# A change to a kernel

A Trainium2 kernel in raw Bass. Each change is traced through the code before it is run; then its result is given, and at the end why.

## The inputs

From the reference program:

~~~python
kernel_name = 'mk_hybrid_d1_jaxref_r8_54b01c'
~~~

The reference program's inputs, by name, type and shape:

~~~text
L0_attn_a_x: float32 [16, 256, 128]
L0_attn_a_Wq: float32 [128, 128]
L0_attn_a_bq: float32 [128]
L0_attn_a_Wk: float32 [128, 128]
L0_attn_a_bk: float32 [128]
L0_attn_a_Wv: float32 [128, 128]
L0_attn_a_bv: float32 [128]
L0_attn_a_Wo: float32 [128, 128]
L0_attn_a_bo: float32 [128]
L0_attn_b_w_attn: float32 [128, 384]
L0_attn_b_b_attn: float32 [384]
L0_attn_b_w_proj: float32 [128, 128]
L0_attn_b_b_proj: float32 [128]
L0_ffn_w_gate: int32 [384, 128]
L0_ffn_w_up: int32 [384, 128]
L0_ffn_w_down: int32 [128, 384]
~~~

## The kernel

This version passes the check below. Parts that the changes do not touch are left out, as marked.

~~~python
from contextlib import ExitStack
import concourse.bass as bass
from concourse import mybir
import numpy as np
F32 = mybir.dt.float32
BF16 = mybir.dt.bfloat16
F32R = mybir.dt.float32r
I32 = mybir.dt.int32
ALU = mybir.AluOpType
ACT = mybir.ActivationFunctionType
AX = mybir.AxisListType
B, T, D, H = 16, 256, 128, 16
HD = D // H
P = 128
TT = T // P
HIDDEN = 384
NC_H = HIDDEN // P
EPS = 1e-5
SCALE = float(np.float32(1.0) / np.sqrt(np.float32(HD)))
STACKS = 4
PARTS = 3
STACK = PARTS * PARTS * HD
SHIFTED = STACK + PARTS
MASK_ROWS = 48
MASKED = SHIFTED + MASK_ROWS
REST = P - MASK_ROWS
NEG = -1.0e30
BISECTIONS = 28
W_SCALE = float(np.float32(1.0 / 127.0))
Q = 4
SEM = 16
ITEMS = 2 * B
V_ROW = 544
NEAR = 3
GROUPS = 3
WA = dict(q=0, qs=128, k=256, ks=384, bq=512, bqs=513, bk=514, bks=515, v=516, o=644, bvc=772, bo=900)
WA_COLS = 1028
WB = dict(q=0, k=128, v=256, o=384, bq=512, bk=513, bv=514, bvc=642, bo=770)
WB_COLS = 898
CC = dict(ident=0, cos=128, sin=384, invk=640, seg=896)
CC_COLS = 1152
CO = dict(mask=0, maskT=128, key_rows=256, query_rows=512)
CO_COLS = 768
ONCE = dict(set_v=-14, ones=-7, wb=6, masks=8, wf=12, sum_bias=20, fold_bias=22, cast_masks=24, cast_weights=40)
X_REST = {1: (3, 5), 11: (5, 8), 27: (8, 12), 43: (12, 16)}
SPARE = {-16: 34, -10: 60}
SPARE_SCORES = 4
SPARE_END = 29
def x_piece(n):
    return sum(first <= n for first, end in X_REST.values()) - 1
class Places:
    pass
def allocate(nc, ctx):
    m = Places()
    def sb(name, shape, dt=F32):
        return ctx.enter_context(nc.sbuf_tensor(name, shape, dt))
    m.x = sb("x", [P, B * TT, D])
    m.x2 = sb("x2", [P, B * TT, D])
    m.wa = sb("wa", [P, WA_COLS])
    m.wb = sb("wb", [P, WB_COLS])
    m.wf_int = m.x2[:, 0:3 * NC_H, :].rearrange("p c d -> p (c d)").bitcast(I32)
    m.co = m.x2[:, 3 * NC_H:3 * NC_H + CO_COLS // D, :].rearrange("p c d -> p (c d)")
    m.wf = sb("wf", [P, 3 * HIDDEN])
    m.w_gate_up = sb("w_gate_up", [P, 2 * HIDDEN], F32R)
    m.cc = sb("cc", [P, CC_COLS])
    m.ident_b = sb("ident_b", [P, P], BF16)
    m.mask_b = sb("mask_b", [P, P], BF16)
    m.maskT_b = sb("maskT_b", [P, P], BF16)
    m.neghalf = sb("neghalf", [P, 4])
    m.one_rows = sb("one_rows", [PARTS * H, T], BF16)
    m.zero_rows = sb("zero_rows", [PARTS * H, T], BF16)
    m.mask_rows = sb("mask_rows", [MASK_ROWS, 2, T], BF16)
    m.bias = sb("out_bias", [P, 2, D])
    m.bq_scaled = sb("bq_scaled", [P, 1])
    m.qs = [sb(f"q_stack{r}", [P, H, T], BF16) for r in range(STACKS)]
    m.ks = [sb(f"k_stack{r}", [P, H, T], BF16) for r in range(STACKS)]
    m.v = [sb(f"v_ext{r}", [P, TT, V_ROW]) for r in range(STACKS)]
    m.pt = sb("probs_t", [P, GROUPS, Q, 2 * T])
    m.a_stats = sb("a_bn_out", [P, TT, 6])
# ... lines 80 to 99 left out
    m.parts = sb("qk_parts", [P, PARTS, 2, T], BF16)
    m.nm = sb("neg_shift", [P, STACKS, H, TT])
    m.nm_rest = sb("neg_shift_rest", [P, H, TT])
    m.nm_parts = sb("neg_shift_parts", [P, TT, PARTS, H], BF16)
# ... lines 104 to 124 left out
    m.banks = ctx.enter_context(nc.psum_tensor("banks", [P, 8, 512], F32))
    m.passed = {e.engine: ctx.enter_context(nc.semaphore(f"passed_{n}"))
                for n, e in (("sp", nc.sync), ("pool", nc.gpsimd), ("dve", nc.vector), ("act", nc.scalar), ("pe", nc.tensor))}
    return m
def v_windows(v, tt):
    return v[:, tt, 0:32 * H].rearrange("p (h c) -> p h c", c=32)
def v_soft(v, tt, first):
    halves = v[:, tt, 0:528].rearrange("p (g x) -> p g x", g=2)[:, :, 0:256]
    return halves.rearrange("p g (e c) -> p g e c", c=32)[:, :, :, first:first + HD]
def v_plain(v, tt):
    groups = v[:, tt, 0:V_ROW].rearrange("p (g x) -> p g x", g=Q)[:, :, 0:128]
    return groups.rearrange("p g (i c) -> p g i c", c=32)[:, :, :, 0:HD]
def is_soft(n):
    return n < B
def wait(eng, s, value):
    if value > 0:
        eng.wait_ge(s, value)
FIRST_STEP = -32
LAST_STEP = 16 * (ITEMS - 1) + 96
AT = dict(a_bn=-29, a_aggr=-28, a_rstd=-27, a_norm=-24, xT=-23, q=-21, k=-18, v=-17,
# ... lines 145 to 151 left out
PLAIN = dict(a_bn=-30, a_norm=-25, v=-16, take_v=-14, store_k=-13, load_q=-13, shift_split_plain=20, shift=22,
             load_shift=23, load_rden=61, xb=67, f_aggr=72, up1=85, hid1=89, down=92)
LATE = ("xb", "proj", "residual", "f_bn", "f_aggr", "f_rstd", "f_norm", "fxT", "gu0", "gu1", "gu2", "up0", "up1", "up2",
        "hid0", "hid1", "hid2", "down", "f_residual", "store_x")
SECOND = dict(a_bn=-17, a_aggr=-17, a_rstd=-17, a_norm=-16, xT=-15, q=-14, cos_q=-14, sin_q=-14,
              k=-13, cos_k=-13, sin_k=-13, v=-10, take_v=-9, split_q=-13, split_k=-12, store_q=-7, load_q=-5,
              store_k=-5, load_k=-2)
def turn(n, what):
    if n == 1 and what in SECOND:
        return SECOND[what]
    nearer = min(16, 4 * (n - B + 1)) if n >= B and what in LATE else 0
    at = AT[what] if is_soft(n) else PLAIN.get(what, AT[what])
    return 16 * n + at - nearer
TURNS = {what: {turn(n, what): n for n in range(ITEMS)} for what in AT}
def due(step, what):
    return TURNS[what].get(step)
def spare_products(step):
    if step in SPARE:
        return SPARE[step]
    return SPARE_SCORES if 0 <= step < SPARE_END and not any(dense_uses(step)) else 0
DENSE_USES = ("q", "k", "v", "fxT", "shift", "gu0", "gu1", "gu2", "xT", "down", "proj")
DENSE_BANKS = (5, 6, 7)
def dense_uses(step):
    for use in DENSE_USES:
        n = due(step, use)
        if n is not None and (use != "k" or is_soft(n)):
            yield use, n
def number_dense_uses():
    order = [u for step in range(FIRST_STEP, LAST_STEP) for u in dense_uses(step)]
    return {u: divmod(i, len(DENSE_BANKS)) for i, u in enumerate(order)}
def q_steps(n):
    return 4 * min(n, B) + 3 * max(n - B, 0)
def wait_apart(m, eng, s, value):
    if not isinstance(value, int):
        eng.wait_ge(s, value)
        eng.sem_inc(m.passed[eng.engine], 1)
    elif value > 0:
        eng.wait_ge(s, value)
class Programs:
    pass
def general_programs(nc, ctx, m, io):
    def sem(name):
        return ctx.enter_context(nc.semaphore(f"g_{name}"))
# ... lines 195 to 232 left out
    q_image = nc.dram_tensor("g_q_image", [5, P, T], BF16, kind="Internal").ap()
    k_image = nc.dram_tensor("g_k_image", [PARTS, P, T], BF16, kind="Internal").ap()
# ... lines 235 to 247 left out
    qs, ks, v = m.qs[0], m.ks[0], m.v[0]
    USES = ("xT", "q", "v", "shift", "proj")
    def used(b, use):
        return b * len(USES) + USES.index(use)
    def tile(x, b, tt):
        return x[:, bass.ds(b * TT + tt, 1), :].rearrange("p o d -> p (o d)")
    def batches(eng, batch):
        batch(0)
        with eng.Fori(1, B) as b:
            batch(b)
    def sp_program(sp):
        def batch(b):
# ... lines 260 to 268 left out
            for rep in range(PARTS):
                rows = slice(rep * PARTS * HD, (rep + 1) * PARTS * HD)
                sp.dma_start(qs[rows, :, :], q_rows[rep * HD:(rep + PARTS) * HD]).then_inc(stack_loaded, SEM)
                sp.dma_start(ks[rows, :, :], k_rows[0:PARTS * HD]).then_inc(stack_loaded, SEM)
            wait_apart(m, sp, dense_free, used(b, "shift") + 1)
            sp.dma_start(qs[STACK:SHIFTED, :, :], m.nmT[:, :]).then_inc(shift_rows, SEM)
            wait_apart(m, sp, f_done, b + 1)
            sp.dma_start(out_d[:, bass.ds(b * TT, TT), :], m.x2[:, bass.ds(b * TT, TT), :]).then_inc(stored, SEM)
        batches(sp, batch)
        sp.wait_ge(stored, B * SEM)
    def pool_program(pool):
        def split(b, which):
            step, done, store, each = ((q_step, q_split, q_stored, 2 * SEM), (k_step, k_split, k_stored, SEM))[which]
            qk = m.qk[:, which, :]
            wait_apart(m, pool, dense_free, used(b, "q") + 1)
            wait_apart(m, pool, store, b * each)
            pool.tensor_copy(m.parts[:, 0, which, :], qk).then_inc(step, 1)
            wait_apart(m, pool, step, b * 3 + 1)
            pool.tensor_tensor(qk, qk, m.parts[:, 0, which, :], ALU.subtract).then_inc(step, 1)
            wait_apart(m, pool, step, b * 3 + 2)
            pool.tensor_copy(m.parts[:, 1, which, :], qk).then_inc(step, 1)
            wait_apart(m, pool, step, b * 3 + 3)
            pool.tensor_tensor(m.parts[:, 2, which, :], qk, m.parts[:, 1, which, :], ALU.subtract).then_inc(done, 1)
        def batch(b):
            wait_apart(m, pool, var_ready, b * TT + TT)
# ... lines 294 to 308 left out
            pool.tensor_tensor(out[2], m.nm_rest[:, :, :], out[1], ALU.subtract).then_inc(shift_split, 1)
            wait_apart(m, pool, dense_free, b * len(USES))
            for tt in range(TT):
                pool.tensor_tensor(m.xb[:, tt, :], tile(m.x, b, tt), w[:, at["bo"]:at["bo"] + D], ALU.add)\
# ... lines 313 to 318 left out
    def dve_program(dve):
# ... lines 320 to 366 left out
        def batch(b):
            for tt in range(TT):
                dve.bn_stats(m.a_stats[:, tt, :], tile(m.x, b, tt)).then_inc(ln_stats, 1)
            wait_apart(m, dve, ln_stats, b * TT + TT)
            for tt in range(TT):
# ... lines 372 to 391 left out
            dve.tensor_tensor(m.x2[:, bass.ds(b * TT, TT), :], dense[:, 0:TT * D].rearrange("p (q d) -> p q d", q=TT),
                              m.xb[:, :, :], ALU.add).then_inc(dense_free, 1)
            wait_apart(m, dve, dense_free, (b + 1) * len(USES))
            for tt in range(TT):
                dve.bn_stats(m.f_stats[:, tt, :], tile(m.x2, b, tt)).then_inc(f_stats, 1)
            wait_apart(m, dve, f_stats, b * TT + TT)
            for tt in range(TT):
# ... lines 399 to 434 left out
    def pe_program(pe):
        def batch(b):
# ... lines 437 to 452 left out
            for h in range(H):
                wait_apart(m, pe, reduced, b * H + (h - 1))
                scores = score_banks[:, h % 2, :]
                for qt in range(TT):
# ... lines 457 to 459 left out
                    ins = pe.matmul(scores[:, first + size - P:first + size], m.ident_b[:, :], m.mask_b[:, :],
                                    start=False, stop=True, skip_group_check=True)
                ins.then_inc(scores_ready, 1)
            wait_apart(m, pe, shift_split, b + 1)
            wait_apart(m, pe, dense_free, used(b, "shift"))
            for qt in range(TT):
                ins = pe.transpose(dense_b[0:PARTS * H, 0, qt * P:(qt + 1) * P],
                                   m.nm_parts[:, qt, :, :].rearrange("p s h -> p (s h)"), m.ident_b[:, :])
            ins.then_inc(dense_full, 1)
            wait_apart(m, pe, shift_rows, (b + 1) * SEM)
            for j in range(H):
                wait_apart(m, pe, probs_ready, b * H + (j - 1))
                shifted = shifted_banks[:, j % 2, :]
                for kt in range(TT):
                    first = kt * T
                    pe.matmul(shifted[:, first:first + T - kt * P], ks[0:SHIFTED, j, kt * P:(kt + 1) * P],
                              qs[0:SHIFTED, j, kt * P:T], start=True, stop=True)
                    ins = pe.matmul(shifted[:, first:first + P], m.ident_b[:, :], m.maskT_b[:, :],
                                    start=False, stop=True, skip_group_check=True)
                ins.then_inc(shifted_ready, 1)
                if j % Q == Q - 1:
# ... lines 481 to 484 left out
                    for kt in range(TT):
                        for i in range(Q):
                            ins = pe.matmul(out_bank[32 * i:32 * i + 32, kt * P:T], v_windows(v, kt)[:, Q * g + i, :],
                                            m.pt[:, g % 2, i, kt * T:(kt + 1) * T - kt * P],
                                            start=(g == 0 and kt == 0), stop=(kt == TT - 1), skip_group_check=True)
                    ins.then_inc(pv_done, 1)
            wait_apart(m, pe, ot_ready, b + 1)
# ... lines 492 to 514 left out
    programs.sp = sp_program
# ... lines 516 to 518 left out
    programs.pe = pe_program
    return programs
def main_phase(nc, ctx, m, io):
    def sem(name):
        return ctx.enter_context(nc.semaphore(name))
# ... lines 524 to 528 left out
    x_near_loaded = sem("x_near_loaded")
    x_rest_loaded = [sem(f"x_rest_loaded{i}") for i in range(len(X_REST))]
    masks_loaded = sem("masks_loaded")
    wf_loaded = sem("wf_loaded")
    wb_loaded = sem("wb_loaded")
    ones_set = sem("ones_set")
    mask_rows_cast = sem("mask_rows_cast")
    mask_rows_loaded = sem("mask_rows_loaded")
    ones_rows = sem("ones_rows")
    consts = sem("consts")
# ... lines 539 to 558 left out
    f_high = sem("f_high")
    full = [sem(f"dense_full{i}") for i in range(len(DENSE_BANKS))]
    freed = [sem(f"dense_freed{i}") for i in range(len(DENSE_BANKS))]
    q_step = sem("q_step")
    k_step = sem("k_step")
# ... lines 564 to 594 left out
    q_image = nc.dram_tensor("q_image", [5, P, T], BF16, kind="Internal").ap()
    k_image = nc.dram_tensor("k_image", [PARTS, P, T], BF16, kind="Internal").ap()
    o_image = nc.dram_tensor("o_image", [2, Q, 4, HD, T], F32, kind="Internal").ap()
    r_image = nc.dram_tensor("r_image", [H, T], F32, kind="Internal").ap()
# ... lines 599 to 609 left out
    def bank(use, n):
        return m.banks[:, DENSE_BANKS[place[use, n][1]], :]
    def wait_filled(eng, use, n):
        turn, i = place[use, n]
        eng.wait_ge(full[i], turn + 1)
    def wait_freed(eng, use, n):
        turn, i = place[use, n]
        eng.wait_ge(freed[i], turn + 1)
    def wait_for_turn(eng, use, n):
        turn, i = place[use, n]
        wait(eng, freed[i], turn)
    def fills(ins, use, n):
        ins.then_inc(full[place[use, n][1]], 1)
    def frees(ins, use, n):
        ins.then_inc(freed[place[use, n][1]], 1)
    def q_loads(n):
        return 3 * n + max(n - B, 0)
    def weights(n):
        return (m.wa, WA) if is_soft(n) else (m.wb, WB)
    def tiles(x, n):
        b = n % B
        return x[:, b * TT:(b + 1) * TT, :]
    def home(n):
        return m.x if is_soft(n) else m.x2
    general = general_programs(nc, ctx, m, io)
    with nc.Block() as block:
        @block.sync
        def _(sp):
            def store_q(n):
                sp.wait_ge(q_split, n + 1)
                wait(sp, q_loaded, q_loads(n) * SEM)
                sp.dma_start(q_image[0:3].rearrange("s p t -> p s t"), m.parts[:, :, 0, :]).then_inc(q_stored, SEM)
                sp.dma_start(q_image[3:5].rearrange("s p t -> p s t"), m.parts[:, 0:2, 0, :]).then_inc(q_stored, SEM)
            def store_k(n):
                sp.wait_ge(k_split, n + 1)
                wait(sp, k_loaded, n * (3 * SEM))
                sp.dma_start(k_image.rearrange("s p t -> p s t"), m.parts[:, :, 1, :]).then_inc(k_stored, SEM)
            def load_q(n):
                r = n % STACKS
                sp.wait_ge(q_stored, (n + 1) * (2 * SEM))
                wait(sp, shifted_ready, (n - STACKS + 1) * H)
                for rep in range(PARTS):
                    rows = slice(rep * PARTS * HD, (rep + 1) * PARTS * HD)
                    sp.dma_start(m.qs[r][rows, :, :], q_rows[rep * HD:(rep + PARTS) * HD]).then_inc(q_loaded, SEM)
                if not is_soft(n):
                    sp.dma_start(m.qs[r][STACK:SHIFTED, :, :], m.zero_rows[:, :]).then_inc(q_loaded, SEM)
            def load_mask_rows(r, which):
                stack = (m.ks, m.qs)[which][r]
                sp.wait_ge(mask_rows_cast, 2)
                src = m.mask_rows[:, which, :].rearrange("c (o t) -> c o t", o=1).broadcast_to((MASK_ROWS, H, T))
                sp.dma_start(stack[SHIFTED:MASKED, :, :], src).then_inc(mask_rows_loaded, SEM)
            def load_k(n):
                r = n % STACKS
                sp.wait_ge(k_stored, (n + 1) * SEM)
                wait(sp, shifted_ready, (n - STACKS + 1) * H)
                for rep in range(PARTS):
                    rows = slice(rep * PARTS * HD, (rep + 1) * PARTS * HD)
                    sp.dma_start(m.ks[r][rows, :, :], k_rows[0:PARTS * HD]).then_inc(k_loaded, SEM)
            def load_shift(n):
                wait_freed(sp, "shift", n)
                sp.dma_start(m.qs[n % STACKS][STACK:SHIFTED, :, :], m.nmT[:, :]).then_inc(shift_rows, SEM)
            def store_out(n):
                sp.wait_ge(ot_ready, n + 1)
                wait(sp, oc_loaded, n * (2 * SEM))
                wait(sp, den_loaded, n * (2 * SEM))
                for g in range(2):
                    sp.dma_start(o_image[g].rearrange("i c d t -> (i c d) t"), m.ot[:, g, :])\
                      .then_inc(ot_stored, SEM)
            def load_out(n):
                sp.wait_ge(ot_stored, (n + 1) * (2 * SEM))
                wait(sp, rden_ready, n)
                for c in range(2):
                    src = o_image[:, :, 2 + c, 0, :].rearrange("g i (s t) -> (g i) s t", t=32)
                    sp.dma_start(m.den[64 * c:64 * c + 64, :], src).then_inc(den_loaded, SEM)
                wait(sp, ocn_ready, n)
                for c in range(2):
                    src = o_image[:, :, c, :, :].rearrange("g i d t -> (g i) d t")
                    sp.dma_start(m.oc[64 * c:64 * c + 64, :], src).then_inc(oc_loaded, SEM)
            def store_rden(n):
                sp.wait_ge(rden_ready, n + 1)
                wait(sp, rden_loaded, n * SEM)
                sp.dma_start(r_image.rearrange("h (s t) -> (h s) t", t=32), m.rden_c[:, :]).then_inc(rden_stored, SEM)
            def load_rden(n):
                sp.wait_ge(rden_stored, (n + 1) * SEM)
                wait(sp, ocn_ready, n)
                src = r_image.rearrange("h (o t) -> h o t", o=1).broadcast_to((H, HD, T))
                sp.dma_start(m.rden[:, :], src).then_inc(rden_loaded, SEM)
            def store_x(n):
                wait_freed(sp, "down", n)
                sp.dma_start(tiles(out_d, n), tiles(m.x2, n)).then_inc(out_stored, SEM)
# ... lines 700 to 705 left out
            for step in range(FIRST_STEP, LAST_STEP):
                if step == ONCE["ones"]:
                    sp.wait_ge(ones_set, 2)
                    for r in range(STACKS):
                        sp.dma_start(m.ks[r][STACK:SHIFTED, :, :], m.one_rows[:, :]).then_inc(ones_rows, SEM)
                if step in X_REST:
                    first, end = X_REST[step]
                    sp.dma_start(m.x[:, first * TT:end * TT, :], x_d[:, first * TT:end * TT, :])\
                      .then_inc(x_rest_loaded[x_piece(first)], SEM)
                if step == ONCE["wb"]:
                    sp.dma_start(m.wb[:, :], io["wb"]).then_inc(wb_loaded, SEM)
# ... lines 717 to 741 left out
                n, j = divmod(step - 3 * H, H)
                if 0 <= n < 2 * STACKS and j == 9:
                    load_mask_rows(*divmod(n, 2))
            sp.wait_ge(flag_step, 3)
# ... lines 746 to 751 left out
        def _(pool):
            def rstd_a(n):
                pool.wait_ge(a_eps, n + 1)
                wait(pool, a_xhat, n * TT)
                pool.tensor_tensor(m.a_rstd[:, :], m.a_ve[:, :], m.neghalf[:, 0:TT], ALU.pow).then_inc(a_rstd, 1)
                pool.tensor_scalar(m.a_neg[:, :], m.a_mv[:, :, 0], -1.0, None, ALU.mult).then_inc(a_rstd, 1)
                pool.wait_ge(a_rstd, 2 * n + 2)
                pool.tensor_tensor(m.a_bias[:, :], m.a_neg[:, :], m.a_rstd[:, :], ALU.mult).then_inc(a_bias, 1)
            def rstd_f(n):
                pool.wait_ge(f_eps, n + 1)
                wait(pool, f_xhat, n * TT)
                pool.tensor_tensor(m.f_rstd[:, :], m.f_ve[:, :], m.neghalf[:, 0:TT], ALU.pow).then_inc(f_rstd, 1)
                pool.tensor_scalar(m.f_neg[:, :], m.f_mv[:, :, 0], -1.0, None, ALU.mult).then_inc(f_rstd, 1)
                pool.wait_ge(f_rstd, 2 * n + 2)
                pool.tensor_tensor(m.f_bias[:, :], m.f_neg[:, :], m.f_rstd[:, :], ALU.mult).then_inc(f_bias, 1)
            def split(n, which):
                step, done, stored, each = ((q_step, q_split, q_stored, 2 * SEM), (k_step, k_split, k_stored, SEM))[which]
                base = q_steps(n)
                qk = m.qk[:, which, :]
                high, middle, low = (m.parts[:, s, which, :] for s in range(PARTS))
                wait_freed(pool, "k" if which and is_soft(n) else "q", n)
                if is_soft(n):
                    pool.tensor_tensor(qk, m.tc[:, which, :], m.ts[:, which, :], ALU.add).then_inc(step, 1)
                    base += 1
                    pool.wait_ge(step, base)
# ... lines 777 to 784 left out
            def split_shift(n):
# ... lines 786 to 789 left out
                if n > 0:
                    wait_filled(pool, "shift", n - 1)
                nm = m.nm[:, n % STACKS, :, :]
                out = [m.nm_parts[:, :, s, :].rearrange("p q h -> p h q") for s in range(PARTS)]
                pool.tensor_copy(out[0], nm).then_inc(shift_step, 1)
# ... lines 795 to 800 left out
            def note_excess(n):
                pool.wait_ge(tau_step, (n - B) * 3 + 3)
                pool.tensor_tensor(m.excess[:, n - B, :, :], m.z8[:, n % 2, :, :, 7], m.nm[:, n % STACKS, :, :], ALU.add)\
                    .then_inc(excess_ready, 1)
            def add_bias(n):
                if n == 0:
                    pool.wait_ge(bias_ready, 2)
                else:
                    wait_freed(pool, "proj", n - 1)
                kind = 0 if is_soft(n) else 1
                for tt in range(TT):
                    pool.tensor_tensor(m.xb[:, tt, :], tiles(m.x, n)[:, tt, :], m.bias[:, kind, :], ALU.add)\
                        .then_inc(xb_ready, 1)
            def normalise(n):
                pool.wait_ge(oc_loaded, (n + 1) * (2 * SEM))
                pool.wait_ge(rden_loaded, (n + 1) * SEM)
                if n > 0:
                    wait_filled(pool, "proj", n - 1)
                pool.tensor_tensor(m.ocn[:, :], m.oc[:, :], m.rden[:, :], ALU.mult).then_inc(ocn_ready, 1)
            def hidden(n, c):
                wait_freed(pool, f"gu{c}", n)
                if n > 0:
                    wait_filled(pool, "down", n - 1)
                k = (n * NC_H + c) % 3
                pool.tensor_tensor(m.hid[:, c, :], m.t1[:, k, :], m.g05[:, k, :], ALU.mult).then_inc(hid_ready, 1)
            def clear_v(n):
                pool.wait_ge(pv_done, (n - STACKS + 1) * Q)
                pool.memset(m.v[n % STACKS][:, :, :], 0.0).then_inc(v_cleared, 1)
            def set_v(r):
                pool.memset(m.v[r][:, :, :], 0.0).then_inc(v_set, 1)
                pool.wait_ge(v_set, 2 * r + 1)
                for tt in range(TT):
                    ins = pool.memset(v_soft(m.v[r], tt, 16), 1.0)
                ins.then_inc(v_set, 1)
# ... lines 835 to 873 left out
        def _(dve):
            def stats_a(n):
                if n == 0:
                    dve.wait_ge(x_loaded, SEM)
                elif n < NEAR:
                    dve.wait_ge(x_near_loaded, SEM)
                elif is_soft(n):
                    dve.wait_ge(x_rest_loaded[x_piece(n)], SEM)
                else:
                    wait_freed(dve, "down", n - B)
                for tt in range(TT):
                    dve.bn_stats(m.a_stats[:, tt, :], tiles(m.x, n)[:, tt, :]).then_inc(a_stats, 1)
            def aggregate_a(n):
                wait(dve, a_bias, n)
                dve.wait_ge(a_stats, n * TT + TT)
                for tt in range(TT):
                    dve.bn_aggr(m.a_mv[:, tt, :], m.a_stats[:, tt, :]).then_inc(a_var, 1)
                dve.wait_ge(a_var, n * TT + TT)
                dve.tensor_scalar(m.a_ve[:, :], m.a_mv[:, :, 1], EPS, None, ALU.add).then_inc(a_eps, 1)
            def stats_f(n):
                wait_freed(dve, "proj", n)
                for tt in range(TT):
                    dve.bn_stats(m.f_stats[:, tt, :], tiles(home(n), n)[:, tt, :]).then_inc(f_stats, 1)
            def aggregate_f(n):
                wait(dve, f_bias, n)
                dve.wait_ge(f_stats, n * TT + TT)
                for tt in range(TT):
                    dve.bn_aggr(m.f_mv[:, tt, :], m.f_stats[:, tt, :]).then_inc(f_var, 1)
                dve.wait_ge(f_var, n * TT + TT)
                dve.tensor_scalar(m.f_ve[:, :], m.f_mv[:, :, 1], EPS, None, ALU.add).then_inc(f_eps, 1)
            def rope_cos(n, which, use):
                wait(dve, (q_split, k_split)[which], n)
                if n == 0:
                    dve.wait_ge(rope_loaded, SEM)
                    dve.wait_ge(wqk_loaded, SEM)
                wait_filled(dve, use, n)
                bias = WA["b" + use]
                dve.scalar_tensor_tensor(m.tc[:, which, :], bank(use, n)[:, 0:T], m.wa[:, bias:bias + 1],
                                         m.cc[:, CC["cos"]:CC["cos"] + T], ALU.add, ALU.mult)
            def rope_sin(n, which, use):
                wait_filled(dve, use, n)
                bias = WA["b" + use + "s"]
                frees(dve.scalar_tensor_tensor(m.ts[:, which, :], bank(use, n)[:, T:2 * T], m.wa[:, bias:bias + 1],
                                               m.cc[:, CC["sin"]:CC["sin"] + T], ALU.add, ALU.mult), use, n)
            def reduce_head(n, h):
                dve.wait_ge(scores_ready, n * H + (h + 1))
                scores = score_banks[:, h % 2, :]
                if is_soft(n):
                    dve.tensor_reduce(m.nm[:, n % STACKS, h, :], scores.rearrange("p (q k) -> p q k", q=TT), AX.X,
                                      ALU.max, negate=True).then_inc(reduced, 1)
                else:
                    if h == 0:
                        wait(dve, excess_ready, n - B - 1)
                    dve.max(m.z8[:, n % 2, h, 0, :], scores[:, 0:P])
                    dve.max(m.z8[:, n % 2, h, 1, :], scores[:, P:P + T]).then_inc(reduced, 1)
            def tau(n):
                b = n - B
# ... lines 931 to 942 left out
            def invert(n):
                dve.wait_ge(den_loaded, (n + 1) * (2 * SEM))
                wait(dve, rden_stored, n * SEM)
                dve.reciprocal(m.rden_c[:, :], m.den[:, :]).then_inc(rden_ready, 1)
            def residual(n):
                wait_filled(dve, "proj", n)
                dve.wait_ge(xb_ready, n * TT + TT)
                frees(dve.tensor_tensor(tiles(home(n), n), bank("proj", n)[:, 0:TT * D].rearrange("p (q d) -> p q d", q=TT),
                                        m.xb[:, :, :], ALU.add), "proj", n)
            def take_fx_low(n):
                dve.wait_ge(f_high, n + 1)
                if n > 0:
                    wait_filled(dve, "gu2", n - 1)
                frees(dve.tensor_tensor(m.f_low[:, :], bank("fxT", n)[:, 0:T], m.f_high[:, :].bitcast(F32), ALU.subtract),
                      "fxT", n)
            def up_times(n, c):
                use = f"gu{c}"
                turn = n * NC_H + c
                dve.wait_ge(gate_read, turn + 1)
                wait(dve, hid_ready, turn - 2)
                frees(dve.scalar_tensor_tensor(m.t1[:, turn % 3, :], m.th[:, turn % 3, :], 1.0, bank(use, n)[:, T:2 * T],
                                               ALU.add, ALU.mult), use, n)
            def residual_f(n):
                wait_filled(dve, "down", n)
                x = tiles(home(n), n)
                frees(dve.tensor_tensor(x, bank("down", n)[:, 0:TT * D].rearrange("p (q d) -> p q d", q=TT), x, ALU.add),
                      "down", n)
            def cast_masks():
                dve.wait_ge(masks_loaded, 2 * SEM)
                dve.tensor_copy(m.mask_b[:, :], m.co[:, CO["mask"]:CO["mask"] + P])
                dve.tensor_copy(m.maskT_b[:, :], m.co[:, CO["maskT"]:CO["maskT"] + P]).then_inc(casts, 1)
                dve.wait_ge(wb_loaded, SEM)
                dve.tensor_scalar(m.bq_scaled[:, :], m.wb[:, WB["bq"]:WB["bq"] + 1], SCALE, None,
                                  ALU.mult).then_inc(bq_ready, 1)
            def cast_weights():
                for which, name in enumerate(("key_rows", "query_rows")):
                    dve.tensor_copy(m.mask_rows[:, which, :], m.co[0:MASK_ROWS, CO[name]:CO[name] + T])\
                       .then_inc(mask_rows_cast, 1)
                dve.wait_ge(wf_loaded, SEM)
                dve.tensor_copy(m.w_gate_up[:, :], m.wf_int[:, 0:2 * HIDDEN]).then_inc(dequantised, 1)
                dve.tensor_scalar(m.wf[:, :], m.wf_int[:, :], W_SCALE, None, ALU.mult).then_inc(dequantised, 1)
            def fold_bias():
                dve.wait_ge(bias_summed, 1)
                dve.tensor_tensor(m.bias[:, 0, :], out_bank[:, 0:D], m.wa[:, WA["bo"]:WA["bo"] + D],
                                  ALU.add).then_inc(bias_ready, 1)
                dve.tensor_tensor(m.bias[:, 1, :], out_bank[:, D:2 * D], m.wb[:, WB["bo"]:WB["bo"] + D],
                                  ALU.add).then_inc(bias_ready, 1)
            for step in range(FIRST_STEP, LAST_STEP):
# ... lines 991 to 993 left out
                if step == AT["a_aggr"] + 1:
                    dve.wait_ge(ident_loaded, SEM)
                    dve.tensor_copy(m.ident_b[:, :], ident).then_inc(ident_cast, 1)
                if step == ONCE["cast_masks"]:
                    cast_masks()
# ... lines 999 to 1044 left out
        def _(act):
            def take_xT(n):
                wait_filled(act, "xT", n)
                if n > 0:
                    wait_filled(act, "v", n - 1)
                frees(act.copy(m.a_xT[:, :], bank("xT", n)[:, 0:T]), "xT", n)
            def take_qk(n):
                wait(act, q_split, n)
                wait(act, k_split, n)
                if n == B:
                    act.wait_ge(bq_ready, 1)
                wait_filled(act, "q", n)
                act.activation(m.qk[:, 0, :], bank("q", n)[:, 0:T], ACT.Identity, bias=m.bq_scaled[:, :], scale=SCALE)
                frees(act.activation(m.qk[:, 1, :], bank("q", n)[:, T:2 * T], ACT.Identity,
                                     bias=m.wb[:, WB["bk"]:WB["bk"] + 1], scale=1.0), "q", n)
            def norm_a(n):
                act.wait_ge(a_bias, n + 1)
                if n > 0:
                    wait_filled(act, "xT", n - 1)
                for tt in range(TT):
                    act.activation(m.a_xhat[:, tt, :], tiles(m.x, n)[:, tt, :], ACT.Identity, bias=m.a_bias[:, tt:tt + 1],
                                   scale=m.a_rstd[:, tt:tt + 1]).then_inc(a_xhat, 1)
            def norm_f(n):
                act.wait_ge(f_bias, n + 1)
                if n > 0:
                    wait_filled(act, "fxT", n - 1)
                for tt in range(TT):
                    act.activation(m.f_xhat[:, tt, :], tiles(home(n), n)[:, tt, :], ACT.Identity, bias=m.f_bias[:, tt:tt + 1],
                                   scale=m.f_rstd[:, tt:tt + 1]).then_inc(f_xhat, 1)
            def take_v(n):
                wait(act, pv_done, (n - STACKS + 1) * Q)
                if n < STACKS:
                    act.wait_ge(v_set, 2 * n + 2)
                if B <= n < B + STACKS:
                    act.wait_ge(v_cleared, n - B + 1)
                wait_filled(act, "v", n)
                v = m.v[n % STACKS]
                for tt in range(TT):
                    src = bank("v", n)[:, tt * D:(tt + 1) * D]
                    if is_soft(n):
                        ins = act.copy(v_soft(v, tt, 0), src.rearrange("p (g e d) -> p g e d", g=2, d=HD))
                    else:
                        ins = act.copy(v_plain(v, tt), src.rearrange("p (g i d) -> p g i d", g=Q, d=HD))
                frees(ins, "v", n)
            def take_shift(n):
                wait(act, shift_rows, n * SEM)
                wait_filled(act, "shift", n)
                rows = bank("shift", n)[0:PARTS * H, :].bitcast(BF16)
                frees(act.copy(m.nmT[:, :], rows[:, 0:T]), "shift", n)
            def probs(n, j):
                g, i = divmod(j, Q)
                wait(act, pv_done, n * Q + g + 1 - GROUPS)
                act.wait_ge(shifted_ready, n * H + j + 1)
                size = 2 * T if is_soft(n) else T + P
                act.activation(m.pt[:, (n * Q + g) % GROUPS, i, 0:size], shifted_banks[:, j % 2, 0:size],
                               ACT.Exp if is_soft(n) else ACT.Relu,
                               scale=SCALE if is_soft(n) else 1.0).then_inc(probs_ready, 1)
            def take_out(n):
                act.wait_ge(pv_done, n * Q + Q)
                if is_soft(n):
                    wait(act, ot_stored, n * (2 * SEM))
                    act.copy(m.ot[:, :, :], out_bank.rearrange("p (g t) -> p g t", g=2)).then_inc(ot_ready, 1)
                else:
                    if n >= B + 2:
                        wait_filled(act, "proj", n - 2)
                    act.copy(m.ob[:, n % 2, :], out_bank[:, 0:T]).then_inc(ot_ready, 1)
            def take_fxT(n):
                wait_filled(act, "fxT", n)
                if n > 0:
                    wait_filled(act, "gu2", n - 1)
                act.copy(m.f_high[:, :], bank("fxT", n)[:, 0:T]).then_inc(f_high, 1)
            def gate(n, c):
                turn = n * NC_H + c
                wait(act, hid_ready, turn - 2)
                wait_filled(act, f"gu{c}", n)
                src = bank(f"gu{c}", n)[:, 0:T]
                act.activation(m.th[:, turn % 3, :], src, ACT.Tanh, scale=0.5 * W_SCALE)
                act.activation(m.g05[:, turn % 3, :], src, ACT.Copy, scale=0.5 * W_SCALE * W_SCALE).then_inc(gate_read, 1)
            for step in range(FIRST_STEP, LAST_STEP):
                if (n := due(step, "take_out")) is not None:
# ... lines 1125 to 1151 left out
        def _(pe):
            def transpose_x(n):
                pe.wait_ge(a_xhat, n * TT + TT)
                if n == 0:
                    pe.wait_ge(ident_loaded, SEM)
                wait_for_turn(pe, "xT", n)
                for tt in range(TT):
                    ins = pe.transpose(bank("xT", n)[:, tt * P:(tt + 1) * P], m.a_xhat[:, tt, :], ident)
                fills(ins, "xT", n)
            def project(n, use):
# ... lines 1162 to 1169 left out
                names = (use, use + "s") if is_soft(n) else ("q", "k")
                for i, name in enumerate(names):
                    ins = pe.matmul(bank(use, n)[:, i * T:(i + 1) * T], w[:, at[name]:at[name] + P], m.a_xT[:, :],
                                    start=True, stop=True)
                fills(ins, use, n)
            def project_v(n):
                w, at = weights(n)
                if n == 0:
                    pe.wait_ge(wvo_loaded, SEM)
                wait_for_turn(pe, "v", n)
                for tt in range(TT):
                    ins = pe.matmul(bank("v", n)[:, tt * D:(tt + 1) * D], m.a_xT[:, tt * P:(tt + 1) * P],
                                    w[:, at["v"]:at["v"] + D], start=True, stop=True)
                fills(ins, "v", n)
            def transpose_shift(n):
                pe.wait_ge(shift_split, n + 1)
                wait_for_turn(pe, "shift", n)
                rows = bank("shift", n)[0:PARTS * H, :].bitcast(BF16)
                for qt in range(TT):
                    ins = pe.transpose(rows[:, qt * P:(qt + 1) * P],
                                       m.nm_parts[:, qt, :, :].rearrange("p s h -> p (s h)"), m.ident_b[:, :])
                fills(ins, "shift", n)
            def project_out(n):
                w, at = weights(n)
                if is_soft(n):
                    pe.wait_ge(ocn_ready, n + 1)
                else:
                    pe.wait_ge(ot_ready, n + 1)
                src = m.ocn if is_soft(n) else m.ob[:, n % 2, :]
                wait_for_turn(pe, "proj", n)
                for tt in range(TT):
                    ins = pe.matmul(bank("proj", n)[:, tt * D:(tt + 1) * D], src[:, tt * P:(tt + 1) * P],
                                    w[:, at["o"]:at["o"] + D], start=True, stop=True)
                fills(ins, "proj", n)
            def transpose_fx(n):
                pe.wait_ge(f_xhat, n * TT + TT)
                wait_for_turn(pe, "fxT", n)
                for tt in range(TT):
                    ins = pe.transpose(bank("fxT", n)[:, tt * P:(tt + 1) * P], m.f_xhat[:, tt, :], ident)
                fills(ins, "fxT", n)
            def gate_and_up(n, c):
                use = f"gu{c}"
                if n == 0:
                    pe.wait_ge(dequantised, 2)
                if c == 0:
                    wait_freed(pe, "fxT", n)
                wait_for_turn(pe, use, n)
                for at, w in ((0, gate_w), (T, up_w)):
                    out = bank(use, n)[:, at:at + T]
                    pe.matmul(out, w[:, c * P:(c + 1) * P], m.f_high[:, :], start=True, stop=False)
                    ins = pe.matmul(out, w[:, c * P:(c + 1) * P], m.f_low[:, :], start=False, stop=True)
                fills(ins, use, n)
            def down(n):
                pe.wait_ge(hid_ready, n * NC_H + NC_H)
                wait_for_turn(pe, "down", n)
                for tt in range(TT):
                    for c in range(NC_H):
                        ins = pe.matmul(bank("down", n)[:, tt * D:(tt + 1) * D], m.hid[:, c, tt * P:(tt + 1) * P],
                                        down_w[:, c * D:(c + 1) * D], start=(c == 0), stop=(c == NC_H - 1))
                fills(ins, "down", n)
            def blocks(scores, size):
                return scores.rearrange("p (t x) -> p t x", t=TT)[:, :, 0:size]
            def twice(mask, size):
                return mask[:, 0:size].rearrange("p (o k) -> p o k", o=1).broadcast_to((P, TT, size))
            def pass1(n, h):
                r = n % STACKS
                qs, ks = m.qs[r], m.ks[r]
                if h == 0:
                    pe.wait_ge(q_loaded, q_loads(n + 1) * SEM)
                    pe.wait_ge(k_loaded, (n + 1) * (3 * SEM))
                if n == B and h == 0:
                    pe.wait_ge(mask_rows_loaded, 2 * STACKS * SEM)
                wait(pe, reduced, n * H + (h - 1))
                scores = score_banks[:, h % 2, :]
                if is_soft(n):
                    for qt in range(TT):
                        ins = pe.matmul(scores[:, qt * T:(qt + 1) * T], qs[0:STACK, h, qt * P:(qt + 1) * P],
                                        ks[0:STACK, h, :], start=True, stop=True)
                else:
                    pe.matmul(scores[:, 0:P], qs[0:MASKED, h, 0:P], ks[0:MASKED, h, 0:P],
                              start=True, stop=True, skip_group_check=True)
                    pe.matmul(scores[:, P:T], qs[0:STACK, h, P:T], ks[0:STACK, h, 0:P],
                              start=False, stop=True, skip_group_check=True)
                    pe.matmul(scores[:, T:T + P], qs[0:MASKED, h, P:T], ks[0:MASKED, h, P:T],
                              start=False, stop=True, skip_group_check=True)
                    ins = pe.matmul(blocks(scores, REST), m.ident_b[:, :], twice(m.mask_b, REST),
                                    start=False, stop=True, skip_group_check=True)
                ins.then_inc(scores_ready, 1)
            def pass2(n, j):
                r = n % STACKS
                qs, ks = m.qs[r], m.ks[r]
                if n == 0 and j == 0:
                    pe.wait_ge(ones_rows, STACKS * SEM)
                if j == 0:
                    pe.wait_ge(shift_rows, (n + 1) * SEM)
                wait(pe, probs_ready, n * H + (j - 1))
                shifted = shifted_banks[:, j % 2, :]
                if is_soft(n):
                    for kt in range(TT):
                        ins = pe.matmul(shifted[:, kt * T:(kt + 1) * T], ks[0:SHIFTED, j, kt * P:(kt + 1) * P],
                                        qs[0:SHIFTED, j, :], start=True, stop=True)
                else:
                    pe.matmul(shifted[:, 0:P], ks[0:MASKED, j, 0:P], qs[0:MASKED, j, 0:P],
                              start=True, stop=True, skip_group_check=True)
                    pe.matmul(shifted[:, P:T], ks[0:SHIFTED, j, 0:P], qs[0:SHIFTED, j, P:T],
                              start=False, stop=True, skip_group_check=True)
                    pe.matmul(shifted[:, T:T + P], ks[0:MASKED, j, P:T], qs[0:MASKED, j, P:T],
                              start=False, stop=True, skip_group_check=True)
                    ins = pe.matmul(blocks(shifted, REST), m.ident_b[:, :], twice(m.maskT_b, REST),
                                    start=False, stop=True, skip_group_check=True)
                ins.then_inc(shifted_ready, 1)
            def pv(n, g):
                pe.wait_ge(probs_ready, n * H + Q * g + Q)
                if g == 0:
                    wait(pe, ot_ready, n)
                v = m.v[n % STACKS]
                for kt in range(TT):
                    skip = 0 if is_soft(n) else kt * P
                    at = (g % 2) * T if is_soft(n) else 0
                    for i in range(Q):
                        ins = pe.matmul(out_bank[32 * i:32 * i + 32, at + skip:at + T],
                                        v_windows(v, kt)[:, Q * g + i, :],
                                        m.pt[:, (n * Q + g) % GROUPS, i, kt * T:(kt + 1) * T - skip],
                                        start=(g == 0 and kt == 0), stop=(kt == TT - 1), skip_group_check=True)
                ins.then_inc(pv_done, 1)
            def spare():
                pe.matmul(shifted_banks[:, 1, 0:T], m.ident_b[:, :], twice(m.ident_b, P), start=True, stop=True)
            def sum_bias():
                pe.wait_ge(wvo_loaded, SEM)
                pe.matmul(out_bank[:, 0:D], m.wa[:, WA["bvc"]:WA["bvc"] + D], m.wa[:, WA["o"]:WA["o"] + D],
                          start=True, stop=True)
                pe.wait_ge(wb_loaded, SEM)
                pe.matmul(out_bank[:, D:2 * D], m.wb[:, WB["bvc"]:WB["bvc"] + D], m.wb[:, WB["o"]:WB["o"] + D],
                          start=True, stop=True).then_inc(bias_summed, 1)
            pe.wait_ge(ident_cast, 1)
            for step in range(FIRST_STEP, LAST_STEP):
                n, h = divmod(step, H)
                if 0 <= n < ITEMS:
                    if step == 16 * B:
                        pe.wait_ge(casts, 1)
                    pass1(n, h)
                if step == ONCE["sum_bias"]:
                    sum_bias()
                for use, n in dense_uses(step):
                    if use == "xT":
# ... lines 1315 to 1319 left out
                    elif use == "shift":
                        transpose_shift(n)
                    elif use == "proj":
                        project_out(n)
                    elif use == "fxT":
                        transpose_fx(n)
                    elif use == "down":
                        down(n)
                    else:
                        gate_and_up(n, int(use[2:]))
                for i in range(spare_products(step)):
                    spare()
                n, j = divmod(step - AT["pass2"], H)
                if 0 <= n < ITEMS:
                    pass2(n, j)
                n, g = divmod(step - AT["pv"], H)
                if 0 <= n < B and g % Q == 0:
                    if n == 0 and g == 0:
                        pe.wait_ge(bias_ready, 2)
                    pv(n, g // Q)
                n, g = divmod(step - AT["pv_pairs"], H)
                if B <= n < ITEMS and g % (2 * Q) == 0:
                    pv(n, g // Q)
                    pv(n, g // Q + 1)
                if step == 16 * ITEMS + 50:
                    pe.wait_ge(flag_step, 2)
                    pe.matmul(m.banks[0:1, 0, 0:1], m.flag[:, :], m.one_col[:, :], start=True, stop=True)                      .then_inc(counted, 1)
            pe.wait_ge(flag_step, 3)
            redo = pe.value_load(m.redo[0:1, 0:1], min_val=0, max_val=1)
            with pe.If(redo > 0):
                pe.wait_ge(main_done, 1)
                general.pe(pe)
def stack_kernel(nc, io):
    with ExitStack() as ctx:
        m = allocate(nc, ctx)
        main_phase(nc, ctx, m, io)
def shape_constants():
    f32 = np.float32
    c = np.zeros((P, CC_COLS + CO_COLS), f32)
    once = c[:, CC_COLS:]
    c[:, CC["ident"]:CC["ident"] + P] = np.eye(P, dtype=f32)
    inv = f32(1.0) / f32(10000.0) ** (np.arange(0, HD, 2, dtype=f32) / f32(HD))
    freqs = np.arange(T, dtype=f32)[:, None] * inv[None, :]
    emb = np.concatenate([freqs, freqs], axis=-1)
    cos, sin = np.cos(emb).astype(f32).T, np.sin(emb).astype(f32).T
    sign = np.where(np.arange(HD) % 2 == 0, f32(-1.0), f32(1.0))[:, None]
    c[:, CC["cos"]:CC["cos"] + T] = np.repeat(cos, H, axis=0)
    c[:, CC["sin"]:CC["sin"] + T] = np.repeat(sin * sign, H, axis=0)
    q, k = np.arange(P)[:, None], np.arange(P)[None, :]
    once[:, CO["mask"]:CO["mask"] + P] = np.where(k > q, f32(NEG), f32(0.0))
    once[:, CO["maskT"]:CO["maskT"] + P] = np.where(q > k, f32(NEG), f32(0.0))
    c[:, CC["invk"]:CC["invk"] + 256] = np.tile(f32(1.0) / np.arange(1, 9, dtype=f32), 32)
    row, col = np.arange(MASK_ROWS)[:, None] + REST, np.arange(T)[None, :] % P
    once[0:MASK_ROWS, CO["key_rows"]:CO["key_rows"] + T] = col == row
    once[0:MASK_ROWS, CO["query_rows"]:CO["query_rows"] + T] = np.where(col < row, f32(NEG), f32(0.0))
    c[:, CC["seg"]:CC["seg"] + 256] = np.tile(np.arange(8) > 0, 32)
    return c
def kernel(**inputs):
    import concourse.bacc as _bacc
    from concourse.bass_utils import run_bass_kernel_spmd as _run
    a = {n: np.asarray(v) for n, v in inputs.items()}
    dm = np.arange(D).reshape(H, HD).T.reshape(-1)
    dms = np.arange(D).reshape(H, HD)[:, np.arange(HD) ^ 1].T.reshape(-1)
    soft_rows = np.arange(D)
    plain_rows = np.arange(D).reshape(Q, Q, HD).transpose(1, 0, 2).reshape(-1)
    def spread(v):
        return np.broadcast_to(v, (P, D))
    def columns(v):
        return np.broadcast_to(v[:, None], (P, D))
    wa = np.concatenate([
        a["L0_attn_a_Wq"].T[:, dm], a["L0_attn_a_Wq"].T[:, dms], a["L0_attn_a_Wk"].T[:, dm],
        a["L0_attn_a_Wk"].T[:, dms], a["L0_attn_a_bq"][dm, None], a["L0_attn_a_bq"][dms, None],
        a["L0_attn_a_bk"][dm, None], a["L0_attn_a_bk"][dms, None], a["L0_attn_a_Wv"].T, a["L0_attn_a_Wo"].T[soft_rows],
        columns(a["L0_attn_a_bv"][soft_rows]), spread(a["L0_attn_a_bo"])], axis=1)
    wat, bat = a["L0_attn_b_w_attn"], a["L0_attn_b_b_attn"]
    wb = np.concatenate([
        wat[:, 0:D][:, dm], wat[:, D:2 * D][:, dm], wat[:, 2 * D:], a["L0_attn_b_w_proj"][plain_rows],
        bat[0:D][dm, None], bat[D:2 * D][dm, None], spread(bat[2 * D:]), columns(bat[2 * D:][plain_rows]),
        spread(a["L0_attn_b_b_proj"])], axis=1)
    wf = np.concatenate([
        a["L0_ffn_w_gate"].T, a["L0_ffn_w_up"].T,
        a["L0_ffn_w_down"].T.reshape(NC_H, P, D).transpose(1, 0, 2).reshape(P, HIDDEN)], axis=1)
    arrays = {"x": a["L0_attn_a_x"], "wa": wa, "wb": wb, "wf": wf, "consts": shape_constants()}
    arrays = {n: np.ascontiguousarray(v) for n, v in arrays.items()}
    nc = _bacc.Bacc("TRN2", target_bir_lowering=False, num_devices=1)
    io = {n: nc.dram_tensor(n + "_in", v.shape, mybir.dt.from_np(v.dtype), kind="ExternalInput").ap()
          for n, v in arrays.items()}
    io["out"] = nc.dram_tensor("out_0", (B, T, D), F32, kind="ExternalOutput").ap()
    stack_kernel(nc, io)
    r = _run(nc, [{n + "_in": v for n, v in arrays.items()}], core_ids=[0])
    return r.results[0]["out_0"]
~~~

## The check

Each version is built for the chip and then run in the instruction-level simulator with its race detector on. The run must end, and the outputs must be finite and agree with the reference within bounds. A version can fail by a data race, a semaphore race, a deadlock, NaN or inf, wrong values, a read of memory that it has not written, or a refusal by the build. The simulator fills memory that was never written with NaN and refuses most reads of bytes that still belong to an earlier tile.

## Change 1, to the kernel above

~~~diff
--- before.py
+++ after.py
@@ -23,8 +23,9 @@
 SHIFTED = STACK + PARTS
 MASK_ROWS = 48
 MASKED = SHIFTED + MASK_ROWS
-REST = P - MASK_ROWS
 NEG = -1.0e30
+FAR = -2.0 ** 100
+NEAR_KEYS = 9
 BISECTIONS = 28
 W_SCALE = float(np.float32(1.0 / 127.0))
 Q = 4
@@ -1227,8 +1228,6 @@
                         ins = pe.matmul(bank("down", n)[:, tt * D:(tt + 1) * D], m.hid[:, c, tt * P:(tt + 1) * P],
                                         down_w[:, c * D:(c + 1) * D], start=(c == 0), stop=(c == NC_H - 1))
                 fills(ins, "down", n)
-            def blocks(scores, size):
-                return scores.rearrange("p (t x) -> p t x", t=TT)[:, :, 0:size]
             def twice(mask, size):
                 return mask[:, 0:size].rearrange("p (o k) -> p o k", o=1).broadcast_to((P, TT, size))
             def pass1(n, h):
@@ -1250,9 +1249,7 @@
                               start=True, stop=True, skip_group_check=True)
                     pe.matmul(scores[:, P:T], qs[0:STACK, h, P:T], ks[0:STACK, h, 0:P],
                               start=False, stop=True, skip_group_check=True)
-                    pe.matmul(scores[:, T:T + P], qs[0:MASKED, h, P:T], ks[0:MASKED, h, P:T],
-                              start=False, stop=True, skip_group_check=True)
-                    ins = pe.matmul(blocks(scores, REST), m.ident_b[:, :], twice(m.mask_b, REST),
+                    ins = pe.matmul(scores[:, T:T + P], qs[0:MASKED, h, P:T], ks[0:MASKED, h, P:T],
                                     start=False, stop=True, skip_group_check=True)
                 ins.then_inc(scores_ready, 1)
             def pass2(n, j):
@@ -1273,9 +1270,7 @@
                               start=True, stop=True, skip_group_check=True)
                     pe.matmul(shifted[:, P:T], ks[0:SHIFTED, j, 0:P], qs[0:SHIFTED, j, P:T],
                               start=False, stop=True, skip_group_check=True)
-                    pe.matmul(shifted[:, T:T + P], ks[0:MASKED, j, P:T], qs[0:MASKED, j, P:T],
-                              start=False, stop=True, skip_group_check=True)
-                    ins = pe.matmul(blocks(shifted, REST), m.ident_b[:, :], twice(m.maskT_b, REST),
+                    ins = pe.matmul(shifted[:, T:T + P], ks[0:MASKED, j, P:T], qs[0:MASKED, j, P:T],
                                     start=False, stop=True, skip_group_check=True)
                 ins.then_inc(shifted_ready, 1)
             def pv(n, g):
@@ -1353,6 +1348,28 @@
     with ExitStack() as ctx:
         m = allocate(nc, ctx)
         main_phase(nc, ctx, m, io)
+def causal_rows():
+    f32 = np.float32
+    keys, queries = np.zeros((MASK_ROWS, P), f32), np.zeros((MASK_ROWS, P), f32)
+    def power(e):
+        return f32(2.0) ** f32(e)
+    row = 0
+    for first in range(1, NEAR_KEYS, 2):
+        keys[row, first], keys[row, first + 1] = power(-43), power(43)
+        queries[row, 0:first] = -power(83)
+        queries[row, first] = -power(-3)
+        row += 1
+    keys[row, NEAR_KEYS:] = 1.0
+    queries[row, 0:NEAR_KEYS - 1] = FAR
+    row += 1
+    for first in range(NEAR_KEYS, P, 3):
+        for c, e in enumerate((-83, 21, 125)[0:P - first]):
+            keys[row, first + c] = power(e)
+        queries[row, NEAR_KEYS - 1:first] = -power(127)
+        for c, e in enumerate((23, -81)[0:P - 1 - first]):
+            queries[row, first + c] = -power(e)
+        row += 1
+    return keys, queries
 def shape_constants():
     f32 = np.float32
     c = np.zeros((P, CC_COLS + CO_COLS), f32)
@@ -1369,9 +1386,9 @@
     once[:, CO["mask"]:CO["mask"] + P] = np.where(k > q, f32(NEG), f32(0.0))
     once[:, CO["maskT"]:CO["maskT"] + P] = np.where(q > k, f32(NEG), f32(0.0))
     c[:, CC["invk"]:CC["invk"] + 256] = np.tile(f32(1.0) / np.arange(1, 9, dtype=f32), 32)
-    row, col = np.arange(MASK_ROWS)[:, None] + REST, np.arange(T)[None, :] % P
-    once[0:MASK_ROWS, CO["key_rows"]:CO["key_rows"] + T] = col == row
-    once[0:MASK_ROWS, CO["query_rows"]:CO["query_rows"] + T] = np.where(col < row, f32(NEG), f32(0.0))
+    key_rows, query_rows = causal_rows()
+    once[0:MASK_ROWS, CO["key_rows"]:CO["key_rows"] + T] = np.tile(key_rows, TT)
+    once[0:MASK_ROWS, CO["query_rows"]:CO["query_rows"] + T] = np.tile(query_rows, TT)
     c[:, CC["seg"]:CC["seg"] + 256] = np.tile(np.arange(8) > 0, 32)
     return c
 def kernel(**inputs):
~~~

### Trace

1. The diff in order.
 - Constants: `REST` goes; `FAR = -2.0 ** 100` and `NEAR_KEYS = 9` arrive.
 - `blocks` goes; `twice` stays.
 - `pass1`, plain branch: the fourth matmul (identity times `m.mask_b`, into columns 0:80 and 256:336 of a score bank) goes. The third now carries `ins`.
 - `pass2`, plain branch: the same with `m.maskT_b` on a shifted bank.
 - New host function `causal_rows`, returning two (48, 128) arrays.
 - `shape_constants`: `key_rows` and `query_rows` in `once` come from it, tiled to 256 columns.

2. Names. The printed uses of `REST` were the two `blocks`/`twice` pairs and the row formula, all gone. `twice` is still used by `spare`. `m.mask_b` and `m.maskT_b` are still written by `cast_masks` and read by the general program. No printed name is orphaned.

3. Host shapes. The near loop takes first = 1, 3, 5, 7, giving rows 0 to 3. Row 4 is the far row. The last loop takes first = 9, 12, ..., 126, which is (126-9)/3+1 = 40 rows, 5 to 44. That is 45 of 48, with the last three zero. At first = 126, `(-83, 21, 125)[0:2]` fills keys 126 and 127, and `(23, -81)[0:1]` fills query 126. There is no index error. `np.tile(key_rows, TT)` is (48, 256), matching the slice.

4. Does each number survive the cast? `mask_rows` is BF16. All entries are powers of two between 2^-83 and 2^127, inside the bf16 normal range, and are exact. No operand is inf.

5. Near keys, product by hand. First = 1: key 1 with query 0 gives 2^-43 * -2^83 = -2^40; key 2 with query 0 gives -2^126, finite; key 1 with query 1 gives -2^-46, negligible; key 2 with query 1 gives -2^40; query 2 onwards gives 0. First = 7 behaves alike for keys 7 and 8. Key 0 has no row and is allowed everywhere. Keys 1 to 8 are masked exactly for k > q.

6. Far keys. For queries 0 to 7, row 4 gives -2^100 to keys 9 to 127, and rows 5 to 44 have zero queries there. For query 8 and up row 4 is zero. With first = 12: key 12, queries 8..11, gives -2^44; query 12 gives -2^-60, allowed; query 13 gives -2^-164, zero in fp32. Key 13: query 12 gives -2^44, query 13 -2^-60. Key 14: query 13 gives -2^44, query 14 zero. Last: key 127, query 126, gives 2^21 * -2^23 = -2^44; query 127 gives zero. Coverage is complete, and no allowed pair gets more than 2^-46 in size.

7. Overflow. Key 13 with queries 8..11 gives 2^21 * -2^127 = -2^148, which is -inf in fp32; key 14 gives -2^252, and also -2^148 at query 12. So -inf does land in score and shifted banks. Does it become NaN? Operands are finite, so no 0 * inf forms. Each key at a given query meets one mask row with a large product, always negative, and the q·k and shift terms are finite. The sum stays -inf; no +inf exists to cancel it.

8. Who reads -inf in pass 1? `dve.max(m.z8[:, n % 2, h, 0, :], scores[:, 0:P])` keeps the top eight. Queries 8 and up in tile 0 have at least nine allowed keys, so -inf is never kept. In tile 1, `scores[:, P:P + T]` has 128 fully allowed keys, so the eight are finite too.

9. Queries 0 to 6 in tile 0 must take masked values. Query 0: one allowed, four of -2^40 (keys 1, 3, 5, 7), three of -2^100. Query 2: three allowed, three of -2^40, two of -2^100. Query 7: eight allowed. All are finite; the -2^126 entries never enter, since 119 keys stand at -2^100. A running sum reaches about -3 * 2^100, smaller in size than seven of the old -1e30.

10. The body of `tau` is left out. For a sparsemax threshold, (sum - 1)/k with k reaching -2^40 is about -3.7e11 or lower, far below any real candidate, and later ones are lower still. `note_excess` adds `z8[..., 7]` to `nm`; it stays finite and negative for short rows.

11. Pass 2: `act.activation(... ACT.Relu ... scale=1.0)` reads 0:384. -2^40 plus a shift is negative, so zero. For -inf, the Trainium skill says ±∞ takes the function's special result; Relu of -inf is 0. `m.pt` is therefore finite and the PV matmuls see no inf.

12. PSUM groups. The first matmul, `start=True`, clears the whole bank's bits; `[P:T]` and `[T:T+P]` then find clear bits and overwrite. All 384 columns read are written. The removed matmul only added to 0:80 and 256:336, now covered by rows 75..122 of the stacks. Three disjoint column ranges remain.

13. Increment on the third matmul: does it cover the earlier two? The Trainium skill states matmuls complete in program order, so `scores_ready` and `shifted_ready` still mark all three, and the counts stay at one per head. `wait(pe, reduced, ...)` and `wait(pe, probs_ready, ...)` still guard bank reuse.

14. Who writes the mask rows before the read? `cast_weights` writes both halves, `sp.wait_ge(mask_rows_cast, 2)` precedes each DMA, and `pe.wait_ge(mask_rows_loaded, 2 * STACKS * SEM)` precedes item B. Rows 75:123 are outside the 0:72 and 72:75 reloads, so they persist. Off-diagonal products stop at `STACK` or `SHIFTED` and get no mask.

15. Weighing. Ordering, groups and coverage close. The riskiest new values are the -inf in the score banks; they stay out of the eight kept values by the count of allowed keys, and `ACT.Relu` turns them to zero. What remains is a check that objects to inf inside PSUM itself, which the printed lines do not show. The forecast is a pass, with an infinity on the way as the main risk.

Verdict before the run: it passes the check (chance of passing: 69 in 100).

### Result

The version produced NaN or inf.

~~~text
NonfiniteError: banks has 4681 nonfinite elements, 28.570556640625%
~~~

## Trying a fix

Step 7 already found the -inf products. The message's 4681 of 16384 elements of `banks` are that step's set in the 128 by 128 block: 4563 for `first` = 9 to 123, and 118 at key 127. The far rows need finite products.

~~~diff
--- before.py
+++ after.py
@@ -1364,8 +1364,8 @@
     row += 1
     for first in range(NEAR_KEYS, P, 3):
-        for c, e in enumerate((-83, 21, 125)[0:P - first]):
+        for c, e in enumerate((-51, 0, 51)[0:P - first]):
             keys[row, first + c] = power(e)
-        queries[row, NEAR_KEYS - 1:first] = -power(127)
-        for c, e in enumerate((23, -81)[0:P - 1 - first]):
+        queries[row, NEAR_KEYS - 1:first] = -power(75)
+        for c, e in enumerate((24, -27)[0:P - 1 - first]):
             queries[row, first + c] = -power(e)
         row += 1
~~~

Masked far products now lie between -2^24 and -2^126, all finite; allowed ones are at most 2^-27 in size. Near rows also stop at -2^126. Rows and shapes are unchanged. The new risk is the weaker mask: a score plus shift above 2^24 would survive Relu, which ordinary scores do not approach. Queries 8 onward keep only allowed values among their eight. The left-out body of `tau` remains a smaller risk with the earlier rows' mixed magnitudes. Chance of passing: 88 in 100.

The patched version passed the check.

The run confirms that finite mask products remove the fault, in simulation only, as the patched version was not run on a chip. The patch cures it and keeps the whole change: 48 rows and no identity-matmul for the diagonal blocks. It gives up margin: the weakest far mask falls from -2^44 to -2^24, and the largest product at an allowed far pair rises from 2^-60 to 2^-27. No other row needs mending.

## Why change 1 failed

The deciding rule comes from the message and from fp32 range: a product of two finite bf16 operands can still pass the fp32 limit, and the run rejects the nonfinite value in `banks`. Before the change the key rows held only 0 and 1 and the query rows only 0 and `NEG`, so every mask product was 0 or -1e30.

Harm on a chip is unclear: the -inf lies only at masked keys and `max` would drop it, but Relu of -inf was not run there.

The trace in hindsight. Step 7 computed the fault correctly: "So -inf does land in score and shifted banks". Steps 8 and 11 then asked only whether it reaches an output. Step 15 set it aside as something "which the printed lines do not show", yet the check lists "NaN or inf" among the failures beside its demand that the outputs be finite. A certain infinity in PSUM already came under that wording, so the forecast should have been a failure by NaN or inf.

Step 11 also overreached: that ±∞ takes a per-function special result does not by itself make Relu's result 0, which is the plain mathematical value. Step 10's bound is also wrong, without effect on the result: at query 6 the eighth kept value is the first -2^40, so the candidate is about -2^40 / 8 = -1.4e11, not -3.7e11 or lower; it is still far below any real candidate. The recounts in steps 3, 5, 6 and 9 hold.

To carry over. When mask values are built as products of large powers of two, bound every product in a row, the pairs far from the diagonal included, against fp32 range. Where the check refuses inf on the way, an overflow in PSUM that later instructions read fails even if they would discard it.
